# Residual and second-norm modulation moved from GpSimd to VectorE, with per-tile first-norm statistics and a new order of row loads, scatters, transposes and queries

A Trainium2 kernel in raw Bass, reviewed for correctness before it was run.

## The reference

~~~python
import numpy as np
import jax
import jax.numpy as jnp
def _softmax(x, axis=-1):
    return jax.nn.softmax(x, axis=axis)
def _gelu(x):
    return jax.nn.gelu(x, approximate=True)
def _silu(x):
    return jax.nn.silu(x)
def _sigmoid(x):
    return jax.nn.sigmoid(x)
def _layernorm(x, axis=-1, eps=1e-05):
    m = jnp.mean(x, axis=axis, keepdims=True)
    v = jnp.var(x, axis=axis, keepdims=True)
    return (x - m) / jnp.sqrt(v + eps)
def _scatter_add(tgt, idx, src, axis=0):
    return tgt.at[idx].add(src)
def _segment_sum(src, seg, n):
    return jax.ops.segment_sum(src, seg, n)
kernel_name = 'mk_adaln_d1_jaxref_r4_9c84b6'
def setup_inputs(seed: int=0):
    np.random.seed(seed)
    _w = jnp.asarray
    def _L0_attn_setup():
        import jax, jax.numpy as jnp
        import numpy as np
        ROPE_THETA = 10000.0
        def rope(t, rot_dim):
            S = t.shape[-2]
            half = rot_dim // 2
            inv_freq = 1.0 / ROPE_THETA ** (jnp.arange(0, rot_dim, 2, dtype=jnp.float32) / rot_dim)
            freqs = jnp.arange(S, dtype=jnp.float32)[:, None] * inv_freq[None, :]
            freqs = jnp.repeat(freqs, 2, axis=-1)
            cos, sin = (jnp.cos(freqs), jnp.sin(freqs))
            t_rot, t_pass = (t[..., :rot_dim], t[..., rot_dim:])
            x = t_rot.reshape(*t_rot.shape[:-1], half, 2)
            rh = jnp.stack([-x[..., 1], x[..., 0]], axis=-1).reshape(t_rot.shape)
            t_rot = t_rot * cos + rh * sin
            return jnp.concatenate([t_rot, t_pass], axis=-1)
        def feature_map(x):
            norm = jnp.sqrt(jnp.sum(x * x, axis=-1, keepdims=True))
            return x / jnp.maximum(norm, 1e-12)
        key = jax.random.key(seed)
        kx, kwi, kwo = jax.random.split(key, 3)
        B, S, D = (8, 1024, 512)
        scale = 0.02
        return {'X': jax.random.normal(kx, (B, S, D), dtype=jnp.float32), 'W_in': jax.random.normal(kwi, (3 * D, D), dtype=jnp.float32) * scale, 'b_in': jnp.zeros((3 * D,), dtype=jnp.float32), 'W_out': jax.random.normal(kwo, (D, D), dtype=jnp.float32) * scale, 'b_out': jnp.zeros((D,), dtype=jnp.float32)}
    _L0_attn_in = _L0_attn_setup()
    def _L0_ffn_setup():
        import jax, jax.numpy as jnp
        import numpy as np
        H = 512
        E = 64
        I = 128
        SI = 128
        TOP_K = 8
        B, T = (2, 128)
        key = jax.random.key(seed)
        ks = jax.random.split(key, 8)
        s = 0.02
        return {'h': jax.random.normal(ks[0], (B, T, H), jnp.float32), 'gate_w': jax.random.normal(ks[1], (E, H), jnp.float32) * s, 'gu_w': jax.random.normal(ks[2], (E, 2 * I, H), jnp.float32) * s, 'dp_w': jax.random.normal(ks[3], (E, H, I), jnp.float32) * s, 'sh_gate_w': jax.random.normal(ks[4], (SI, H), jnp.float32) * s, 'sh_up_w': jax.random.normal(ks[5], (SI, H), jnp.float32) * s, 'sh_down_w': jax.random.normal(ks[6], (H, SI), jnp.float32) * s, 'sh_gate1_w': jax.random.normal(ks[7], (1, H), jnp.float32) * s}
    _L0_ffn_in = _L0_ffn_setup()
    _L0_c = _w((lambda *s: np.random.randn(*s).astype(np.float32) * 0.05)(4, 512))
    _L0_wmod = _w((lambda *s: np.random.randn(*s).astype(np.float32) * 0.05)(512, 6 * 512) * 512 ** (-0.5))
    _d = {'L0_attn_X': _L0_attn_in['X'], 'L0_attn_W_in': _L0_attn_in['W_in'], 'L0_attn_b_in': _L0_attn_in['b_in'], 'L0_attn_W_out': _L0_attn_in['W_out'], 'L0_attn_b_out': _L0_attn_in['b_out'], 'L0_ffn_gate_w': _L0_ffn_in['gate_w'], 'L0_ffn_gu_w': _L0_ffn_in['gu_w'], 'L0_ffn_dp_w': _L0_ffn_in['dp_w'], 'L0_ffn_sh_gate_w': _L0_ffn_in['sh_gate_w'], 'L0_ffn_sh_up_w': _L0_ffn_in['sh_up_w'], 'L0_ffn_sh_down_w': _L0_ffn_in['sh_down_w'], 'L0_ffn_sh_gate1_w': _L0_ffn_in['sh_gate1_w'], 'L0_c': _L0_c, 'L0_wmod': _L0_wmod}
    _x0 = _d['L0_attn_X']
    _d['L0_attn_X'] = jax.random.normal(jax.random.fold_in(jax.random.key(seed), 1), (4, 512, 512), dtype=_x0.dtype)
    del _x0
    return _d
def reference(L0_attn_X, L0_attn_W_in, L0_attn_b_in, L0_attn_W_out, L0_attn_b_out, L0_ffn_gate_w, L0_ffn_gu_w, L0_ffn_dp_w, L0_ffn_sh_gate_w, L0_ffn_sh_up_w, L0_ffn_sh_down_w, L0_ffn_sh_gate1_w, L0_c, L0_wmod):
    def _L0_attn_ref(X, W_in, b_in, W_out, b_out):
        import jax, jax.numpy as jnp
        import numpy as np
        ROPE_THETA = 10000.0
        def rope(t, rot_dim):
            S = t.shape[-2]
            half = rot_dim // 2
            inv_freq = 1.0 / ROPE_THETA ** (jnp.arange(0, rot_dim, 2, dtype=jnp.float32) / rot_dim)
            freqs = jnp.arange(S, dtype=jnp.float32)[:, None] * inv_freq[None, :]
            freqs = jnp.repeat(freqs, 2, axis=-1)
            cos, sin = (jnp.cos(freqs), jnp.sin(freqs))
            t_rot, t_pass = (t[..., :rot_dim], t[..., rot_dim:])
            x = t_rot.reshape(*t_rot.shape[:-1], half, 2)
            rh = jnp.stack([-x[..., 1], x[..., 0]], axis=-1).reshape(t_rot.shape)
            t_rot = t_rot * cos + rh * sin
            return jnp.concatenate([t_rot, t_pass], axis=-1)
        def feature_map(x):
            norm = jnp.sqrt(jnp.sum(x * x, axis=-1, keepdims=True))
            return x / jnp.maximum(norm, 1e-12)
        D = X.shape[-1]
        QKV = jnp.einsum('bsd,ed->bse', X, W_in) + b_in
        Q, K, V = jnp.split(QKV, 3, axis=-1)
        rot_dim = D // 2
        Q = rope(Q, rot_dim)
        K = rope(K, rot_dim)
        A = jnp.sum(feature_map(K) * V, axis=-2)
        Y = A[:, None, :] * Q
        Y = jnp.einsum('bsd,ed->bse', Y, W_out) + b_out
        return Y + X
    def _L0_ffn_ref(h, gate_w, gu_w, dp_w, sh_gate_w, sh_up_w, sh_down_w, sh_gate1_w):
        import jax, jax.numpy as jnp
        import numpy as np
        H = 512
        E = 64
        I = 128
        SI = 128
        TOP_K = 8
        B, T = (2, 128)
        Bb, Tt, Hh = h.shape
        x = h.reshape(Bb * Tt, Hh)
        N = x.shape[0]
        logits = x @ gate_w.T
        topv, topi = jax.lax.top_k(logits, TOP_K)
        rw = jax.nn.softmax(topv.astype(jnp.float32), axis=-1).astype(x.dtype)
        W = jnp.zeros((N, E), x.dtype).at[jnp.arange(N)[:, None], topi].set(rw)
        gu = jnp.einsum('nh,eih->nei', x, gu_w)
        gate, up = (gu[..., :I], gu[..., I:])
        inter = jax.nn.silu(gate) * up
        inter_w = inter * W[:, :, None]
        out = jnp.einsum('nei,ehi->nh', inter_w, dp_w)
        sh_inter = jax.nn.silu(x @ sh_gate_w.T) * (x @ sh_up_w.T)
        sh_out = sh_inter @ sh_down_w.T
        sh_g = jax.nn.sigmoid(x @ sh_gate1_w.T)
        out = out + sh_g * sh_out
        return out.reshape(Bb, Tt, Hh)
    x = L0_attn_X
    mod = (_silu(L0_c) @ L0_wmod).reshape(L0_c.shape[0], 6, 1, -1)
    sa, ca, ga, sb, cb, gb = (mod[:, 0], mod[:, 1], mod[:, 2], mod[:, 3], mod[:, 4], mod[:, 5])
    ga = (2 * (ga >= 0) - 1) * jnp.maximum(jnp.abs(ga), 0.25)
    gb = (2 * (gb >= 0) - 1) * jnp.maximum(jnp.abs(gb), 0.25)
    h = _layernorm(x, axis=-1) * (1 + ca) + sa
    x = x + ga * _L0_attn_ref(h, L0_attn_W_in, L0_attn_b_in, L0_attn_W_out, L0_attn_b_out)
    h = _layernorm(x, axis=-1) * (1 + cb) + sb
    x = x + gb * _L0_ffn_ref(h, L0_ffn_gate_w, L0_ffn_gu_w, L0_ffn_dp_w, L0_ffn_sh_gate_w, L0_ffn_sh_up_w, L0_ffn_sh_down_w, L0_ffn_sh_gate1_w)
    return x
_drawn_inputs = setup_inputs
def setup_inputs(seed=0):
    import zlib
    import numpy as np
    out = dict(_drawn_inputs(seed))
    spreads = {'L0_attn_b_in': (0.0, 0.312), 'L0_attn_b_out': (0.0, 0.35)}
    factors = {'L0_ffn_gate_w': 8.0,
     'L0_ffn_gu_w': 8.0,
     'L0_ffn_dp_w': 8.0,
     'L0_ffn_sh_gate_w': 8.0,
     'L0_ffn_sh_up_w': 8.0,
     'L0_ffn_sh_down_w': 8.0,
     'L0_ffn_sh_gate1_w': 8.0}
    for name, (base, spread) in spreads.items():
        noise = np.random.default_rng([zlib.crc32(name.encode()), seed]).standard_normal(out[name].shape)
        drawn = base * np.exp(spread * noise) if base else spread * noise
        out[name] = jnp.asarray(drawn.astype(out[name].dtype))
    for name, factor in factors.items():
        out[name] = (out[name] * factor).astype(out[name].dtype)
    return out
~~~

## The kernel before

This version passed the check below.

Parts that the change does not touch are left out, as marked.

~~~python
from contextlib import ExitStack
import numpy as np
import concourse.bass as bass
from concourse import mybir
ALU = mybir.AluOpType
ACT = mybir.ActivationFunctionType
F32 = mybir.dt.float32
BF16 = mybir.dt.bfloat16
I32 = mybir.dt.int32
U32 = mybir.dt.uint32
P = 128
BATCH = 4
SEQ = 512
D = 512
KC = D // P
TPB = SEQ // P
TOKENS = BATCH * SEQ
TILES = TOKENS // P
ROT = D // 2
HALF = ROT // 2
EXPERTS = 64
TOPK = 8
INNER = 128
EV = EXPERTS + 1
GU = 2 * INNER
WROW = KC * GU + D
WSLOTS = 4
SLOT_COLS = TOKENS // P
PAIRS = TOKENS * TOPK
XW = D + EXPERTS
EXPERT_TILES = TOKENS * TOPK // P + EXPERTS
PLAN = EXPERT_TILES + 8
ROUND = 8
AHEAD = 7
YBUFS = 4
ROUNDS = EXPERT_TILES // ROUND
assert AHEAD <= ROUND == PLAN - EXPERT_TILES
DUMMY_COL = EV * SLOT_COLS
BACK = 5
EARLY = 2
LATE = TOPK - EARLY
BY_PE = 4
NMOD = 6
LN_EPS = 1e-5
NEG = -3.0e38
ROOT_GUESS = 1.8348545e-20
C_ID, C_TRI, C_TRI65, C_FLAT = 0, 128, 256, 256 + EV
CONSTS = C_FLAT + PLAN
class Tally:
    def __init__(self, sem, start=0):
        self.sem, self.start, self.n = sem, start, 0
    def mark(self, ins):
        ins.then_inc(self.sem, 1)
        self.n += 1
        return self.start + self.n
def build(nc, x_in, w_in, b_col, b_row, w_out, b_out, gates, experts, c_t, w_mod, tables, rope_rows,
          rope_cols, out):
    slots = nc.dram_tensor("slot_table", [P * EXPERTS * SLOT_COLS, 1], I32)
    h2_rows = nc.dram_tensor("h2_rows", [TOKENS, XW], F32)
    y_rows = nc.dram_tensor("y_rows", [PAIRS, D], F32)
    h2t_kept = nc.dram_tensor("h2t_kept", [P, KC * SEQ], F32)
    mod_rows = nc.dram_tensor("mod_rows", [BATCH, NMOD * D], F32)
    ctx = ExitStack()
    with ctx:
        def sb(name, shape, dt=F32):
            return ctx.enter_context(nc.sbuf_tensor(name, shape, dt))
        def sem(name):
            return ctx.enter_context(nc.semaphore(name))
        x = sb("x", [P, TILES * D])
        front = sb("front", [P, KC * NMOD * D])
        region = [front[:, i * KC * D:(i + 1) * KC * D] for i in range(NMOD)]
        wmod = [region[i].rearrange("p (k d) -> p k d", k=KC) for i in (0, 3, 4, 1, 2, 5)]
        hT = region[0].rearrange("p (k s) -> p k s", k=KC)
        qT = region[1].rearrange("p (k s) -> p k s", k=KC)
        woa = region[2].rearrange("p (k s) -> p k s", k=KC)
        kv = region[3].rearrange("p (i d) -> p i d", i=TPB)
        kb, vb, rope_t, pool_t = (region[4][:, i * D:(i + 1) * D] for i in range(4))
        rope_q = [region[5][:, D:2 * D], region[5][:, 2 * D:3 * D]]
        shared_out = region[5][:, 3 * D:4 * D]
        shared_w = sb("shared_w", [P, WROW])
        shared_act = sb("shared_act", [P, SEQ])
        shared_inter = sb("shared_inter", [P, SEQ])
        square_junk = shared_act[:, :]
        wqkv = sb("wqkv", [P, KC * 3 * D])
        win = wqkv[:, :].rearrange("p (k e) -> p k e", k=KC)
        wo = sb("wo", [P, KC, D])
# ... lines 87 to 103 left out
        tbl = sb("tbl", [P, DUMMY_COL + 1], I32)
        pair = sb("pair", [P, TILES, TOPK], I32)
        first_row = sb("first_row", [P, EXPERTS], I32)
        bqc = sb("bqc", [P, KC])
        cT = sb("cT", [P, KC * BATCH])
        silu_c = sb("silu_c", [P, KC * BATCH])
        firstc = sb("firstc", [P, 2 * KC * BATCH])
        secondc = sb("secondc", [P, 2 * KC * BATCH])
        stats = sb("stats", [P, TPB, 6])
        mean_var = sb("mean_var", [P, TPB, 2])
        rstd = sb("rstd", [P, TPB])
        shift = sb("shift", [P, TPB])
        stats2 = sb("stats2", [P, TPB, 6])
        mean_var2 = sb("mean_var2", [P, TPB, 2])
        rstd2 = sb("rstd2", [P, TPB])
        shift2 = sb("shift2", [P, TPB])
        ksq = sb("ksq", [P, TPB])
        krn = sb("krn", [P, TPB])
        var = sb("var", [P, 3, TPB])
        corr = sb("corr", [P, 3, TPB])
        asum = sb("asum", [P, KC])
        logit = sb("logit", [P, TPB, EV])
        topv = sb("topv", [P, TPB, TOPK])
        ntop = sb("ntop", [P, TPB])
        replaced = sb("replaced", [P, TPB, EXPERTS])
# ... lines 129 to 181 left out
        bank = [ctx.enter_context(nc.psum_tensor(f"bank{i}", [P, 512], F32)) for i in range(8)]
# ... lines 183 to 301 left out
        y_view = y_rows[:, :].rearrange("(g p k) d -> g p k d", p=P, k=TOPK)
        def x_at(g):
            return x[:, bass.ds(g * D, D)]
        def mod_row(m, b):
            return mod_rows[b, m * D:(m + 1) * D].unsqueeze(0).to_broadcast([P, D])
        def apart(eng):
            eng.nop(nofuse=True)
        FIRST_TURN = (3, 5, 6, 7)
        LAST = BATCH - 1
        KEPT, HELD = 1, 2
# ... lines 312 to 316 left out
        HT = TPB // 2
        def finish_h2(eng, b, tiles=range(TPB)):
            eng.wait_ge(s_rows_b, 32 * (b + 1))
            eng.wait_ge(s_tpC, KC * (b + 1))
# ... lines 321 to 328 left out
        def _(sp):
# ... lines 330 to 350 left out
            def load_rows_a(b):
                for m in range(3):
                    sp.dma_start(rows_a[:, m, :], mod_row(m, b)).then_inc(s_rows_a, 16)
            def load_rows_b(b):
                for m in range(2):
# ... lines 356 to 366 left out
            for b in range(2, BATCH):
                sp.dma_start(x_tiles[:, b * TPB:(b + 1) * TPB, :], x_view[b]).then_inc(s_xrest, 16)
            store_rows(1)
            load_rows_b(0)
            for b in range(BATCH):
                sp.dma_start(rows_g[:, b, :], mod_row(5, b)).then_inc(s_rows_g, 16)
            sp.dma_start(shared_w[:, :], experts[0]).then_inc(s_shw, 16)
            sp.wait_ge(s_fill, 3)
            sp.dma_start(slots[:, :].rearrange("(p c) w -> p (c w)", p=P), tbl[:, 0:EXPERTS * SLOT_COLS]).then_inc(s_prefill, 16)
            def next_rows_a(b):
                sp.wait_ge(s_woa, KC * b)
                sp.wait_ge(s_res, TPB * b)
                load_rows_a(b)
            for b in range(BATCH):
                if b + 1 < BATCH:
                    next_rows_a(b + 1)
                if b == KEPT:
                    sp.wait_ge(s_h2T, KC * (KEPT + 1))
                    sp.dma_start(h2t_kept[:, :], h2T[:, :, :].rearrange("p c s -> p (c s)")).then_inc(s_kept, 16)
                if b == LAST:
                    sp.wait_ge(s_q, KC * BATCH)
                    sp.wait_ge(s_kept, 16)
                    sp.dma_start(hT.rearrange("p c s -> p (c s)"), h2t_kept[:, :]).then_inc(s_again, 16)
                sp.wait_ge(s_h2, TPB * (b + 1))
                sp.dma_start(h2_view[b], h2[:, :, :]).then_inc(s_h2w, 16)
                sp.wait_ge(s_wt, b + 1)
                sp.dma_start(w_view[b], wtok[:, :, :]).then_inc(s_ww, 16)
                if b + 1 < BATCH:
                    load_rows_b(b + 1)
            def load_w(e):
                slot = (e & (WSLOTS - 1)) * WROW
                sp.dma_start(wqkv[:, bass.ds(slot, WROW)], experts[bass.ds(e, 1)].rearrange("o p w -> (o p) w")).then_inc(s_w, 16)
            for e in range(1, WSLOTS + 1):
# ... lines 400 to 402 left out
            for done in s_scat:
                sp.wait_ge(done, 16 * TOPK * TILES // 2)
            for i in range(4):
                n = EXPERTS * SLOT_COLS // 4
# ... lines 407 to 417 left out
            for k in range(EARLY):
                e = sp.value_load(far_e[k:k + 1, 0:1], min_val=1, max_val=EXPERTS)
                tiles = sp.value_load(cum_i[0:1, bass.ds(e, 1)], min_val=1, max_val=EXPERT_TILES)
                for landed in s_sc:
                    sp.wait_ge(landed, ((tiles + (YBUFS - 1)) >> (YBUFS.bit_length() - 1)) * 16)
                    apart(sp)
                for g in range(TILES):
                    sp.dma_start(early[k][g], y_view[g, :, TOPK - 1 - k, :]).then_inc(s_early[k], 16)
            sp.wait_ge(s_w, 16 * EXPERTS)
            used = rounds_used(sp)
            for landed in s_sc:
                sp.wait_ge(landed, used * (16 * ROUND // YBUFS))
            apart(sp)
            def read_back(g):
# ... lines 432 to 434 left out
            for g in range(BACK):
                read_back(g)
            for g in range(TILES):
                sp.wait_ge(s_fo, g + 1)
                if g + BACK < TILES:
                    read_back(g + BACK)
                sp.dma_start(out_view[:, g:g + 1, :], x_tiles[:, g:g + 1, :]).then_inc(s_out, 16)
            sp.wait_ge(s_out, 16 * TILES)
        @block.gpsimd
        def _(pool):
            pool.iota(tbl[:, :], pattern=[[0, DUMMY_COL + 1]], base=PAIRS, channel_multiplier=0).then_inc(s_fill, 1)
            pool.iota(pair[:, :, :], pattern=[[P * TOPK, TILES], [1, TOPK]], base=0, channel_multiplier=TOPK).then_inc(s_fill, 1)
            pool.iota(first_row[:, :], pattern=[[TOKENS, EXPERTS]], base=0, channel_multiplier=0).then_inc(s_fill, 1)
            PRES = 2 * TPB
            def residual(b, tiles=range(TPB)):
                for i in tiles:
                    t = Tally(s_pres, PRES * b + 2 * i)
                    g = x_at(b * TPB + i)
                    pool.wait_ge(s_rows_a, 48 * (b + 1))
                    pool.wait_ge(s_xn, TPB * b + i + 1)
                    if i:
                        pool.wait_ge(s_res, TPB * b + i)
                    elif b:
                        pool.wait_ge(s_res, TPB * b)
                    apart(pool)
                    a = t.mark(pool.tensor_tensor(pool_t, xn[:, i, :], rows_a[:, 1, :], ALU.mult))
                    c = t.mark(pool.tensor_tensor(g, g, rows_a[:, 2, :], ALU.add))
                    pool.wait_ge(s_pres, c)
                    apart(pool)
                    pool.tensor_tensor(g, g, pool_t, ALU.add).then_inc(s_res, 1)
            def scatter(b, first, last):
                pool.wait_ge(s_place, b + 1)
                for n in range(first, last):
                    i, k = n // TOPK, n % TOPK
                    if b == LAST and n == HT * TOPK:
                        pool.wait_ge(s_place, b + 2)
                    pool.indirect_dma_start(
                        out=slots[:, :], out_offset=bass.IndirectOffsetOnAxis(ap=place[b % 2][:, i, k:k + 1], axis=0),
                        in_=pair[:, b * TPB + i, k:k + 1], in_offset=None).then_inc(s_scat[b % 2], 16)
            def landed(b, n):
                pool.wait_ge(s_scat[b % 2], 16 * (TOPK * TPB * (b // 2) + n))
            residual(0)
            head = 12
            for b in range(BATCH):
                if b + 1 < BATCH:
                    for i in range(TPB):
                        residual(b + 1, [i])
                        if b:
                            scatter(b - 1, head + 3 * i, head + 3 * i + 3)
                    for i in range(TPB):
                        finish_h2(pool, b, [i])
                        if b:
                            scatter(b - 1, 2 * head + 2 * i, 2 * head + 2 * i + 2)
                    if b == 0:
                        pool.wait_ge(s_prefill, 16)
                        pool.wait_ge(s_fill, 3)
                    if b + 1 < LAST:
                        scatter(b, 0, head)
                    else:
                        scatter(b, 0, head // 2)
                        landed(b, head // 2)
                        scatter(b, head // 2, head)
                else:
                    for n in range(head, TOPK * TPB, 5):
                        landed(b - 1, n)
                        scatter(b - 1, n, n + 5)
                    scatter(b, 0, TOPK * TPB)
            pool.wait_ge(s_tbl[0], 16)
            pool.wait_ge(s_plan, 2)
            pool.wait_ge(s_h2w, 16 * BATCH)
            pool.wait_ge(s_ww, 16 * BATCH)
            pool.wait_ge(s_o, TPB * BATCH)
            pool.wait_ge(s_shg, KEPT + 1)
            def gather(t, s):
                if not (isinstance(t, int) and t < ROUND):
                    pool.wait_ge(s_T, t - ROUND + 1)
                    pool.wait_ge(s_wgt, t - ROUND + 1)
                apart(pool)
                pool.indirect_dma_start(
                    out=xg[s], out_offset=None, in_=h2_rows[:, :],
# ... lines 515 to 540 left out
            for k in range(EARLY):
                pool.wait_ge(s_early[k], 16 * TILES)
            for g in range(TILES):
                pool.tensor_tensor(early[0][g], early[0][g], early[1][g], ALU.add).then_inc(s_esum, 1)
        @block.scalar
        def _(sc):
            sc.wait_ge(s_cT, 16)
            sc.activation(silu_c[:, :], cT[:, :], ACT.Silu).then_inc(s_silu, 1)
            def norm1(b):
                sc.wait_ge(s_mv, b + 1)
                if b:
                    sc.wait_ge(s_tpA, KC * b)
                    sc.wait_ge(s_res, TPB * b)
                for i in range(TPB):
                    sc.activation(xn[:, i, :], x_at(b * TPB + i), ACT.Identity, bias=shift[:, i:i + 1],
                                  scale=rstd[:, i:i + 1]).then_inc(s_xn, 1)
            def turned_h(b, part=range(KC)):
                sc.wait_ge(s_modv, 1)
                if b:
                    sc.wait_ge(s_q, KC * b)
                for c in part:
                    sc.wait_ge(s_tpA, KC * b + c + 1)
                    at = c * BATCH + b
                    sc.activation(hT[:, c, :], bank[c % 2 if b else FIRST_TURN[c]][:, :], ACT.Identity, bias=firstc[:, at:at + 1],
                                  scale=firstc[:, KC * BATCH + at:KC * BATCH + at + 1]).then_inc(s_hT, 1)
            def key_norms(b, tiles=range(TPB)):
                for i in tiles:
                    sc.wait_ge(s_kro, TPB * b + i + 1)
                    if i == 0 and b:
                        sc.wait_ge(s_rn, b)
                    if i == 0 and b == 2:
                        sc.wait_ge(s_shi, 1)
                    if i or b:
                        sc.wait_ge(s_ksq, TPB * b + i)
                    sc.activation(square_junk, kb, ACT.Square, accum_out=ksq[:, i:i + 1]).then_inc(s_ksq, 1)
            def take_q(b, part=range(KC)):
                if b:
# ... lines 578 to 580 left out
                for c in part:
                    sc.wait_ge(s_q, KC * b + c + 1)
                    sc.activation(qT[:, c, :], bank[4 + c % 2][:, :], ACT.Identity,
                                  bias=bqc[:, c:c + 1]).then_inc(s_qT, 1)
            def norm2(b):
                if b:
                    sc.wait_ge(s_h2w, 16 * b)
                sc.wait_ge(s_mv2, b + 1)
                for i in range(TPB):
                    sc.activation(h2[:, i, :], x_at(b * TPB + i), ACT.Identity, bias=shift2[:, i:i + 1],
                                  scale=rstd2[:, i:i + 1]).then_inc(s_xn2, 1)
            def turned_h2(b, part=range(KC)):
                if b == HELD:
# ... lines 594 to 598 left out
                for c in part:
                    sc.wait_ge(s_tpC, KC * b + c + 1)
                    at = c * BATCH + b
                    sc.activation(h2T[:, c, :], bank[c % 2][:, :], ACT.Identity, scale=secondc[:, at:at + 1],
                                  bias=secondc[:, KC * BATCH + at:KC * BATCH + at + 1]).then_inc(s_h2T, 1)
            def norm2_half(b, j):
                if j == 0:
                    sc.wait_ge(s_h2w, 16 * b)
                sc.wait_ge(s_mv2, b + 1 + j)
                for i in range(HT * j, HT * j + HT):
                    sc.activation(h2[:, i, :], x_at(b * TPB + i), ACT.Identity, bias=shift2[:, i:i + 1],
                                  scale=rstd2[:, i:i + 1]).then_inc(s_xn2, 1)
            def turned_h2_half(b, j):
                sc.wait_ge(s_res, TPB * BATCH)
                for c in range(KC):
                    sc.wait_ge(s_tpC, KC * b + 2 * j + c // 2 + 1)
                    at = c * BATCH + b
                    sc.activation(xn[:, c, HT * P * j:HT * P * (j + 1)],
                                  bank[c // 2][:, HT * P * (c % 2):HT * P * (c % 2 + 1)], ACT.Identity,
                                  scale=secondc[:, at:at + 1],
                                  bias=secondc[:, KC * BATCH + at:KC * BATCH + at + 1]).then_inc(s_h2T, 1)
            def exponents(b):
                if b:
                    sc.wait_ge(s_wt, b)
                sc.wait_ge(s_top, b + 1)
                for i in range(TPB):
                    sc.activation(etop[:, i, :], logit[:, i, 1:EV], ACT.Exp, bias=ntop[:, i:i + 1]).then_inc(s_ex, 1)
                if b:
                    sc.wait_ge(s_gate, b)
                sc.activation(esh[:, :], logit[:, :, 0], ACT.Exp, scale=-1.0).then_inc(s_ex, 1)
            def shared_silu(b):
                sc.wait_ge(s_shg, b + 1)
                if b == KEPT:
                    sc.wait_ge(s_shi, 1)
                sc.wait_ge(s_ksq, TPB * (2 if b == 0 else BATCH))
                sc.activation(act_of[b], bank[gate_banks[b]][:, :], ACT.Silu).then_inc(s_shs, 1)
            norm1(0)
# ... lines 636 to 699 left out
        def _(ve):
            def step(t, ins):
                ve.wait_ge(t.sem, t.mark(ins))
            t0 = Tally(s_v)
            ve.memset(ones_bf[:, :], 1.0).then_inc(s_cst, 1)
            ve.memset(ones1[:, :], 1.0).then_inc(s_cst, 1)
            ve.memset(mask[:, :, 0:1], 1.0).then_inc(s_cst, 1)
            ve.memset(seen[:, TPB, :], 0.0).then_inc(s_cst, 1)
            def one_over_root(t, n, to, last, cols=slice(0, TPB)):
                step(t, ve.tensor_scalar(to.bitcast(I32), var[:, n, cols].bitcast(I32), 1, 0x7fffffff,
                                         ALU.logical_shift_right, ALU.bitwise_xor))
                step(t, ve.tensor_scalar(to, to, ROOT_GUESS, None, ALU.mult))
                for i in range(3):
                    step(t, ve.scalar_tensor_tensor(out=corr[:, n, cols], in0=to, scalar=-0.5, in1=to, op0=ALU.mult, op1=ALU.mult))
                    step(t, ve.tensor_tensor(corr[:, n, cols], corr[:, n, cols], var[:, n, cols], ALU.mult))
                    done = ve.scalar_tensor_tensor(out=to, in0=corr[:, n, cols], scalar=1.5, in1=to, op0=ALU.add, op1=ALU.mult)
                    if last is None or i < 2:
                        step(t, done)
                    else:
                        done.then_inc(last, 1)
            def stats1(b):
                t = Tally(s_vl, (2 * TPB + 12) * b)
                if b:
                    ve.wait_ge(s_xn, TPB * b)
                    ve.wait_ge(s_mv, b)
                for i in range(TPB):
                    a = t.mark(ve.bn_stats(stats[:, i, :], x_at(b * TPB + i)))
                for i in range(TPB):
                    ve.wait_ge(s_vl, a - TPB + 1 + i)
                    apart(ve)
                    c = t.mark(ve.bn_aggr(mean_var[:, i, :], stats[:, i, :]))
                ve.wait_ge(s_vl, c)
                step(t, ve.tensor_scalar(var[:, 0, :], mean_var[:, :, 1], LN_EPS, None, ALU.add))
                one_over_root(t, 0, rstd[:, :], None)
                ve.scalar_tensor_tensor(out=shift[:, :], in0=mean_var[:, :, 0], scalar=-1.0, in1=rstd[:, :],
                                        op0=ALU.mult, op1=ALU.mult).then_inc(s_mv, 1)
            ve.wait_ge(s_x0, 16)
            stats1(0)
            ve.wait_ge(s_const, 16)
            ve.tensor_copy(tri_bf[:, :], const[:, C_TRI:C_TRI + P]).then_inc(s_cst, 1)
            ve.wait_ge(s_mod, 2)
            t0.mark(ve.tensor_copy(first[0], mod_bank[0]))
            step(t0, ve.tensor_scalar(first[1], mod_bank[1], 1.0, None, ALU.add))
            ve.nop().then_inc(s_first, 1)
            ve.wait_ge(s_modT, 1)
            ve.tensor_copy(firstc[:, :], bank[2][:, 0:2 * KC * BATCH]).then_inc(s_modv, 1)
# ... lines 746 to 759 left out
            VA = TPB * 6 + 11
            VQ = 4 + 1
            def keys_values(b, tiles=range(TPB)):
                for i in tiles:
                    t = Tally(s_va, VA * b + 6 * i)
# ... lines 765 to 780 left out
                    if i == 0 and b:
                        ve.wait_ge(s_as, b)
                    ve.tensor_tensor(kv[:, i, :], kb, vb, ALU.mult).then_inc(s_kvp, 1)
            def key_roots(b):
                t = Tally(s_va, VA * b + 6 * TPB)
# ... lines 786 to 811 left out
            def weigh_w_out(b):
                t = Tally(s_vq, VQ * b + VQ - 1)
                ve.wait_ge(s_as, b + 1)
                ve.wait_ge(s_rows_a, 48 * (b + 1))
                if b:
                    ve.wait_ge(s_woa, KC * b)
# ... lines 818 to 820 left out
                for k in range(KC):
                    ve.scalar_tensor_tensor(out=woa[:, k, :], in0=wo[:, k, :], scalar=asum[:, k:k + 1],
                                            in1=rows_a[:, 0, :], op0=ALU.mult, op1=ALU.mult).then_inc(s_woa, 1)
            VD = 5 + TPB
            def spots(b, at, t):
# ... lines 826 to 829 left out
            def places(b):
                t = Tally(s_vd, VD * b)
                flat = lambda a: a[:, :, :].rearrange("p i e -> p (i e)")
                ve.wait_ge(s_rk, TPB * (b + 1))
                ve.wait_ge(s_fill, 3)
                step(t, ve.tensor_copy(rank_i[:, :, :], bank[6][:, 8:8 + TPB * EV].rearrange("p (i e) -> p i e", e=EV)[:, :, 1:EV]))
                ve.nop().then_inc(s_rd, 1)
# ... lines 837 to 844 left out
                if b >= 2:
                    ve.wait_ge(s_scat[b % 2], 16 * TOPK * TPB * (b // 2))
                spots(b, slice(0, TPB), t)
                assert t.n == VD, t.n
# ... lines 849 to 861 left out
            VB = 3 * TPB + 12
            def add_x(b, i, t=None):
# ... lines 864 to 868 left out
                ve.wait_ge(s_o, TPB * b + i + 1)
                ve.wait_ge(s_res, TPB * b + i + 1)
                step(t, ve.tensor_tensor(g, bank[4 + i % 2][:, :], g, ALU.add))
                ve.nop().then_inc(s_or, 1)
# ... lines 873 to 888 left out
            def choose_half(b, j, t):
                at = slice(HT * j, HT * j + HT)
                if j == 0:
# ... lines 892 to 894 left out
                    step(t, ve.tensor_copy(seen[:, 0, :], seen[:, TPB, :]))
                ve.wait_ge(s_g, TPB * b + HT * (j + 1))
                step(t, ve.tensor_copy(logit[:, at, :].rearrange("p i e -> p (i e)"),
                                       bank[7][:, HT * j * EV:HT * (j + 1) * EV]))
# ... lines 899 to 910 left out
            def places_half(b, j, t):
                at = slice(HT * j, HT * j + HT)
                ve.wait_ge(s_rk, TPB * b + HT * (j + 1))
                if j == 0:
                    ve.wait_ge(s_scat[b % 2], 16 * TOPK * TPB * (b // 2))
                step(t, ve.tensor_copy(rank_i[:, at, :],
                                       bank[6][:, 8:8 + TPB * EV].rearrange("p (i e) -> p i e", e=EV)[:, at, 1:EV]))
# ... lines 918 to 928 left out
            VC = 3 + 3 * TPB
# ... lines 930 to 951 left out
            def shared_inner(b):
# ... lines 953 to 955 left out
                ve.tensor_tensor(inter_of[b], bank[gate_banks[b] + 1][:, :], act_of[b], ALU.mult).then_inc(s_shi, 1)
            def shared_sum(b, tiles=range(TPB)):
                ve.wait_ge(s_rows_g, 16 * BATCH)
                for i in tiles:
                    g = b * TPB + i
                    ve.wait_ge(s_shd, g + 1)
                    if g:
                        ve.wait_ge(s_shx, g)
                    ve.scalar_tensor_tensor(out=shared_out, in0=bank[down_banks[b][i]][:, :], scalar=gate_sh[:, g:g + 1],
                                            in1=rows_g[:, b, :], op0=ALU.mult, op1=ALU.mult).then_inc(s_sht, 1)
                    ve.wait_ge(s_sht, g + 1)
                    ve.tensor_tensor(x_at(g), x_at(g), shared_out, ALU.add).then_inc(s_shx, 1)
            ve.wait_ge(s_att, 16 * 3)
            keys_values(0)
            key_roots(0)
            ve.wait_ge(s_x1, 16)
            stats1(1)
            away_from_zero(5, modr[1][:, 2, :])
            t0.mark(ve.tensor_scalar(modr[1][:, 0, :], mod_bank[4], 1.0, None, ALU.add))
            step(t0, ve.tensor_copy(modr[1][:, 1, :], mod_bank[3]))
            ve.nop().then_inc(s_modr, 1)
            ve.wait_ge(s_late, 16 * 4)
            rope_queries(0)
            take_sums(0)
            ve.wait_ge(s_modT, 2)
            ve.tensor_copy(secondc[:, :], bank[0][:, 0:2 * KC * BATCH]).then_inc(s_modv, 1)
            weigh_w_out(0)
            ve.wait_ge(s_xrest, 16 * (BATCH - 2))
            for b in range(BATCH):
                if b + 1 < BATCH:
                    for i in range(TPB):
                        add_x(b, i)
                        if b == 1:
                            shared_sum(0, range(i, i + 1))
                    roots2(b)
                    keys_values(b + 1, range(0, 2))
                    choose(b)
                    keys_values(b + 1, range(2, 3))
                    places(b)
                    keys_values(b + 1, range(3, 4))
                    key_roots(b + 1)
                    weights(b)
                    rope_queries(b + 1)
                    if b + 2 < BATCH:
                        stats1(b + 2)
                    take_sums(b + 1)
                    weigh_w_out(b + 1)
                    if b == 0:
                        shared_inner(0)
                else:
                    tb, tc, td = Tally(s_vb, VB * b), Tally(s_vc, VC * b), Tally(s_vd, VD * b)
                    add_x(b, 0, tb)
                    add_x(b, 1, tb)
                    roots2_half(b, 0, tb)
                    add_x(b, 2, tb)
                    add_x(b, 3, tb)
                    roots2_half(b, 1, tb)
# ... lines 1013 to 1027 left out
                    for k in range(EARLY):
                        ve.max(far[:, k, :], ktop[:, :, TOPK - 1 - k]).then_inc(s_far, 1)
                    ve.wait_ge(s_cum, 1)
                    step(t0, ve.tensor_copy(cum[:, :], bank[6][0:EV, 1:2]))
# ... lines 1032 to 1099 left out
            for g in range(TILES):
# ... lines 1101 to 1107 left out
                step(tf, ve.tensor_tensor(part[:, 4, :], part[:, 4, :], rows_g[:, g // TPB, :], ALU.mult))
                ve.tensor_tensor(x_at(g), x_at(g), part[:, 4, :], ALU.add).then_inc(s_fo, 1)
        @block.tensor
        def _(pe):
# ... lines 1112 to 1124 left out
            for c in range(KC):
                for i in range(TPB):
                    if c == 0:
                        pe.wait_ge(s_xn, i + 1)
                    mm = pe.transpose(bank[FIRST_TURN[c]][:, i * P:(i + 1) * P], xn[:, i, c * P:(c + 1) * P], ident)
                mm.then_inc(s_tpA, 1)
# ... lines 1131 to 1136 left out
            modulate(2)
            def turn_h(b, part=range(KC)):
                for c in part:
                    if c < 2 and b >= 2:
# ... lines 1141 to 1145 left out
                    for i in range(TPB):
                        if c == 0:
                            pe.wait_ge(s_xn, TPB * b + i + 1)
                        mm = pe.transpose(bank[c % 2][:, i * P:(i + 1) * P], xn[:, i, c * P:(c + 1) * P], ident)
                    mm.then_inc(s_tpA, 1)
            def keys_values(b, *groups):
# ... lines 1152 to 1154 left out
                for i, j in groups or [(i, j) for i in range(TPB) for j in range(2)]:
# ... lines 1156 to 1160 left out
                    mm.then_inc(s_kv, 1)
            def queries(b, part=range(KC)):
                for c in part:
                    if c < 2 and b:
# ... lines 1165 to 1170 left out
                    mm.then_inc(s_q, 1)
            def sum_keys(b):
                pe.wait_ge(s_rn, b + 1)
                pe.wait_ge(s_kvp, TPB * (b + 1))
# ... lines 1175 to 1178 left out
                mm.then_inc(s_ar, 1)
            def turn_sums(b):
                pe.wait_ge(s_arow, b + 1)
                pe.wait_ge(s_cst, 2)
# ... lines 1183 to 1221 left out
            def turn_h2_half(b, j):
                pe.wait_ge(s_xn2, TPB * b + HT * (j + 1))
                pe.wait_ge(s_hT, KC * BATCH)
                pe.wait_ge(s_h2T, KC * b + KC * j)
# ... lines 1226 to 1231 left out
            def score_half(b, j):
# ... lines 1233 to 1235 left out
                for i in range(HT * j, HT * j + HT):
# ... lines 1237 to 1239 left out
                    mm.then_inc(s_g, 1)
            def shared_gate_up(b, halves=range(2)):
                pe.wait_ge(s_shw, 16)
                if b == KEPT:
# ... lines 1244 to 1246 left out
                if b == HELD:
                    pe.wait_ge(s_or, TPB * BATCH)
                pe.wait_ge(s_kvr, 2 * TPB * (2 if b == 0 else BATCH))
                if b == KEPT:
                    pe.wait_ge(s_sht, TPB)
# ... lines 1252 to 1256 left out
                if j == 1:
                    mm.then_inc(s_shg, 1)
            def shared_down(b, tiles=range(TPB)):
                pe.wait_ge(s_shi, b + 1)
                for i in tiles:
# ... lines 1262 to 1270 left out
                    pe.matmul(bank[down_banks[b][i]][:, :], inter_of[b][:, i * P:(i + 1) * P], shared_w[:, KC * GU:WROW],
                              start=True, stop=True).then_inc(s_shd, 1)
            def rank(b, tiles=range(TPB)):
                pe.wait_ge(s_woa, KC * (b + 1))
                if b:
# ... lines 1276 to 1288 left out
            pe.wait_ge(s_win[0], 16)
            queries(0, range(0, 3))
            pe.wait_ge(s_modr, 2)
            sum_keys(0)
            queries(0, range(3, KC))
            for m in range(2):
                for c in range(KC):
                    at = (m * KC + c) * BATCH
                    mm = pe.transpose(bank[0][:, at:at + BATCH], modr[1][:, m, c * P:(c + 1) * P], ident[0:BATCH, 0:BATCH])
            mm.then_inc(s_modT, 1)
            turn_sums(0)
            pe.wait_ge(s_modv, 2)
            turn_h(1)
            pe.wait_ge(s_late, 16 * 4)
            pe.wait_ge(s_cst, 5)
            for b in range(BATCH):
                for i in range(TPB):
                    project(b, i)
                    if b == 1:
                        shared_down(0, range(i, i + 1))
                if b == LAST:
                    turn_h2_half(b, 0)
                    score_half(b, 0)
                    turn_h2_half(b, 1)
                    rank(b, range(0, HT))
                    score_half(b, 1)
                    rank(b, range(HT, TPB))
                else:
                    keys_values(b + 1, (0, 0), (0, 1), (1, 0))
                    turn_h2(b, range(0, 2))
                    keys_values(b + 1, (1, 1))
                    turn_h2(b, range(2, KC))
                    keys_values(b + 1, (2, 0))
                    score(b)
                    keys_values(b + 1, (2, 1), (3, 0))
                    rank(b)
                    keys_values(b + 1, (3, 1))
                    if b == 0:
                        queries(1)
                        sum_keys(1)
                        shared_gate_up(0, range(0, 1))
                        turn_sums(1)
                        turn_h(2, range(0, 2))
                        shared_gate_up(0, range(1, 2))
                        turn_h(2, range(2, KC))
                    else:
                        queries(b + 1, range(0, 3))
                        sum_keys(b + 1)
                        queries(b + 1, range(3, KC))
                        turn_sums(b + 1)
                        if b + 2 < BATCH:
                            turn_h(b + 2)
            shared_gate_up(KEPT)
            pe.wait_ge(s_rd, BATCH)
            pe.matmul(bank[6][0:EV, 0:1], seen[:, TPB, :], ones_bf[:, 0:1], start=True, stop=True).then_inc(s_cnt, 1)
            shared_gate_up(HELD, range(0, 1))
            pe.wait_ge(s_ntile, 1)
            pe.matmul(bank[6][0:EV, 1:2], const[0:EV, C_TRI65:C_TRI65 + EV], tiles_f[:, :], start=True, stop=True)
            pe.matmul(bank[6][0:1, 8:8 + EV], tiles_f[:, :], const[0:EV, C_TRI65:C_TRI65 + EV],
                      start=True, stop=True).then_inc(s_cum, 1)
            shared_gate_up(HELD, range(1, 2))
            pe.wait_ge(s_past, 1)
            pe.matmul(bank[7][0:1, 0:PLAN], col_step[:, :], past[:, :], start=True, stop=True)
# ... lines 1352 to 1408 left out
            pe.wait_ge(s_plan, 2)
            pe.wait_ge(s_shx, TILES)
            turn(0, 0, 0)
            turn(1, 0, 1)
# ... lines 1413 to 1465 left out
def kernel(**inputs):
# ... lines 1467 to 1470 left out
    for name, a in _layout(inputs).items():
        arrays[f"in_{name}"] = a
        args.append(nc.dram_tensor(f"in_{name}", a.shape, mybir.dt.from_np(a.dtype), kind="ExternalInput").ap())
    out = nc.dram_tensor("out_dram", (TOKENS, D), F32, kind="ExternalOutput").ap()
# ... lines 1475 to 1478 left out
~~~

## The change

The first-norm residual and the finishing of `h2` leave GpSimd for VectorE, so in its loop over batches GpSimd only scatters routing slots. The residual becomes two fused instructions that rebuild x from its normalised copy, `(rows_a[1] + std) * xn + mean + rows_a[2]`. This needs `std` and a statistics column for every tile instead of every batch. With those columns kept apart, statistics can run earlier, and TensorE's turns and queries are re-ordered to fill its waits.

~~~diff
--- before.py
+++ after.py
@@ -73,9 +73,9 @@
         hT = region[0].rearrange("p (k s) -> p k s", k=KC)
         qT = region[1].rearrange("p (k s) -> p k s", k=KC)
         woa = region[2].rearrange("p (k s) -> p k s", k=KC)
         kv = region[3].rearrange("p (i d) -> p i d", i=TPB)
-        kb, vb, rope_t, pool_t = (region[4][:, i * D:(i + 1) * D] for i in range(4))
+        kb, vb, rope_t, res_t = (region[4][:, i * D:(i + 1) * D] for i in range(4))
         rope_q = [region[5][:, D:2 * D], region[5][:, 2 * D:3 * D]]
         shared_out = region[5][:, 3 * D:4 * D]
         shared_w = sb("shared_w", [P, WROW])
         shared_act = sb("shared_act", [P, SEQ])
@@ -109,11 +109,12 @@
         silu_c = sb("silu_c", [P, KC * BATCH])
         firstc = sb("firstc", [P, 2 * KC * BATCH])
         secondc = sb("secondc", [P, 2 * KC * BATCH])
         stats = sb("stats", [P, TPB, 6])
-        mean_var = sb("mean_var", [P, TPB, 2])
-        rstd = sb("rstd", [P, TPB])
-        shift = sb("shift", [P, TPB])
+        mean_var = sb("mean_var", [P, TILES, 2])
+        rstd = sb("rstd", [P, TILES])
+        shift = sb("shift", [P, TILES])
+        std = sb("std", [P, TILES])
         stats2 = sb("stats2", [P, TPB, 6])
         mean_var2 = sb("mean_var2", [P, TPB, 2])
         rstd2 = sb("rstd2", [P, TPB])
         shift2 = sb("shift2", [P, TPB])
@@ -376,18 +377,19 @@
             def next_rows_a(b):
                 sp.wait_ge(s_woa, KC * b)
                 sp.wait_ge(s_res, TPB * b)
                 load_rows_a(b)
+            next_rows_a(1)
             for b in range(BATCH):
-                if b + 1 < BATCH:
-                    next_rows_a(b + 1)
                 if b == KEPT:
                     sp.wait_ge(s_h2T, KC * (KEPT + 1))
                     sp.dma_start(h2t_kept[:, :], h2T[:, :, :].rearrange("p c s -> p (c s)")).then_inc(s_kept, 16)
                 if b == LAST:
                     sp.wait_ge(s_q, KC * BATCH)
                     sp.wait_ge(s_kept, 16)
                     sp.dma_start(hT.rearrange("p c s -> p (c s)"), h2t_kept[:, :]).then_inc(s_again, 16)
+                if b + 2 < BATCH:
+                    next_rows_a(b + 2)
                 sp.wait_ge(s_h2, TPB * (b + 1))
                 sp.dma_start(h2_view[b], h2[:, :, :]).then_inc(s_h2w, 16)
                 sp.wait_ge(s_wt, b + 1)
                 sp.dma_start(w_view[b], wtok[:, :, :]).then_inc(s_ww, 16)
@@ -444,25 +446,8 @@
         def _(pool):
             pool.iota(tbl[:, :], pattern=[[0, DUMMY_COL + 1]], base=PAIRS, channel_multiplier=0).then_inc(s_fill, 1)
             pool.iota(pair[:, :, :], pattern=[[P * TOPK, TILES], [1, TOPK]], base=0, channel_multiplier=TOPK).then_inc(s_fill, 1)
             pool.iota(first_row[:, :], pattern=[[TOKENS, EXPERTS]], base=0, channel_multiplier=0).then_inc(s_fill, 1)
-            PRES = 2 * TPB
-            def residual(b, tiles=range(TPB)):
-                for i in tiles:
-                    t = Tally(s_pres, PRES * b + 2 * i)
-                    g = x_at(b * TPB + i)
-                    pool.wait_ge(s_rows_a, 48 * (b + 1))
-                    pool.wait_ge(s_xn, TPB * b + i + 1)
-                    if i:
-                        pool.wait_ge(s_res, TPB * b + i)
-                    elif b:
-                        pool.wait_ge(s_res, TPB * b)
-                    apart(pool)
-                    a = t.mark(pool.tensor_tensor(pool_t, xn[:, i, :], rows_a[:, 1, :], ALU.mult))
-                    c = t.mark(pool.tensor_tensor(g, g, rows_a[:, 2, :], ALU.add))
-                    pool.wait_ge(s_pres, c)
-                    apart(pool)
-                    pool.tensor_tensor(g, g, pool_t, ALU.add).then_inc(s_res, 1)
             def scatter(b, first, last):
                 pool.wait_ge(s_place, b + 1)
                 for n in range(first, last):
                     i, k = n // TOPK, n % TOPK
@@ -472,34 +457,15 @@
                         out=slots[:, :], out_offset=bass.IndirectOffsetOnAxis(ap=place[b % 2][:, i, k:k + 1], axis=0),
                         in_=pair[:, b * TPB + i, k:k + 1], in_offset=None).then_inc(s_scat[b % 2], 16)
             def landed(b, n):
                 pool.wait_ge(s_scat[b % 2], 16 * (TOPK * TPB * (b // 2) + n))
-            residual(0)
-            head = 12
-            for b in range(BATCH):
-                if b + 1 < BATCH:
-                    for i in range(TPB):
-                        residual(b + 1, [i])
-                        if b:
-                            scatter(b - 1, head + 3 * i, head + 3 * i + 3)
-                    for i in range(TPB):
-                        finish_h2(pool, b, [i])
-                        if b:
-                            scatter(b - 1, 2 * head + 2 * i, 2 * head + 2 * i + 2)
-                    if b == 0:
-                        pool.wait_ge(s_prefill, 16)
-                        pool.wait_ge(s_fill, 3)
-                    if b + 1 < LAST:
-                        scatter(b, 0, head)
-                    else:
-                        scatter(b, 0, head // 2)
-                        landed(b, head // 2)
-                        scatter(b, head // 2, head)
-                else:
-                    for n in range(head, TOPK * TPB, 5):
-                        landed(b - 1, n)
-                        scatter(b - 1, n, n + 5)
-                    scatter(b, 0, TOPK * TPB)
+            pool.wait_ge(s_prefill, 16)
+            pool.wait_ge(s_fill, 3)
+            for b in range(BATCH - 1):
+                for n in range(0, TOPK * TPB, TOPK):
+                    scatter(b, n, n + TOPK)
+                    landed(b, n + TOPK)
+            scatter(LAST, 0, TOPK * TPB)
             pool.wait_ge(s_tbl[0], 16)
             pool.wait_ge(s_plan, 2)
             pool.wait_ge(s_h2w, 16 * BATCH)
             pool.wait_ge(s_ww, 16 * BATCH)
@@ -551,10 +517,10 @@
                 if b:
                     sc.wait_ge(s_tpA, KC * b)
                     sc.wait_ge(s_res, TPB * b)
                 for i in range(TPB):
-                    sc.activation(xn[:, i, :], x_at(b * TPB + i), ACT.Identity, bias=shift[:, i:i + 1],
-                                  scale=rstd[:, i:i + 1]).then_inc(s_xn, 1)
+                    sc.activation(xn[:, i, :], x_at(b * TPB + i), ACT.Identity, bias=shift[:, b * TPB + i:b * TPB + i + 1],
+                                  scale=rstd[:, b * TPB + i:b * TPB + i + 1]).then_inc(s_xn, 1)
             def turned_h(b, part=range(KC)):
                 sc.wait_ge(s_modv, 1)
                 if b:
                     sc.wait_ge(s_q, KC * b)
@@ -717,23 +683,36 @@
                         step(t, done)
                     else:
                         done.then_inc(last, 1)
             def stats1(b):
-                t = Tally(s_vl, (2 * TPB + 12) * b)
-                if b:
-                    ve.wait_ge(s_xn, TPB * b)
+                t = Tally(s_vl, (2 * TPB + 13) * b)
+                at = slice(b * TPB, (b + 1) * TPB)
+                if b:
                     ve.wait_ge(s_mv, b)
                 for i in range(TPB):
                     a = t.mark(ve.bn_stats(stats[:, i, :], x_at(b * TPB + i)))
                 for i in range(TPB):
                     ve.wait_ge(s_vl, a - TPB + 1 + i)
                     apart(ve)
-                    c = t.mark(ve.bn_aggr(mean_var[:, i, :], stats[:, i, :]))
+                    c = t.mark(ve.bn_aggr(mean_var[:, b * TPB + i, :], stats[:, i, :]))
                 ve.wait_ge(s_vl, c)
-                step(t, ve.tensor_scalar(var[:, 0, :], mean_var[:, :, 1], LN_EPS, None, ALU.add))
-                one_over_root(t, 0, rstd[:, :], None)
-                ve.scalar_tensor_tensor(out=shift[:, :], in0=mean_var[:, :, 0], scalar=-1.0, in1=rstd[:, :],
+                step(t, ve.tensor_scalar(var[:, 0, :], mean_var[:, at, 1], LN_EPS, None, ALU.add))
+                one_over_root(t, 0, rstd[:, at], None)
+                step(t, ve.tensor_tensor(std[:, at], var[:, 0, :], rstd[:, at], ALU.mult))
+                ve.scalar_tensor_tensor(out=shift[:, at], in0=mean_var[:, at, 0], scalar=-1.0, in1=rstd[:, at],
                                         op0=ALU.mult, op1=ALU.mult).then_inc(s_mv, 1)
+            def residual(b, tiles=range(TPB)):
+                for i in tiles:
+                    g = b * TPB + i
+                    ve.wait_ge(s_rows_a, 48 * (b + 1))
+                    ve.wait_ge(s_xn, g + 1)
+                    if g:
+                        ve.wait_ge(s_res, g)
+                    ve.scalar_tensor_tensor(out=res_t, in0=rows_a[:, 1, :], scalar=std[:, g:g + 1], in1=xn[:, i, :],
+                                            op0=ALU.add, op1=ALU.mult).then_inc(s_pres, 1)
+                    ve.wait_ge(s_pres, g + 1)
+                    ve.scalar_tensor_tensor(out=x_at(g), in0=res_t, scalar=mean_var[:, g, 0:1], in1=rows_a[:, 2, :],
+                                            op0=ALU.add, op1=ALU.add).then_inc(s_res, 1)
             ve.wait_ge(s_x0, 16)
             stats1(0)
             ve.wait_ge(s_const, 16)
             ve.tensor_copy(tri_bf[:, :], const[:, C_TRI:C_TRI + P]).then_inc(s_cst, 1)
@@ -967,8 +946,9 @@
                     ve.tensor_tensor(x_at(g), x_at(g), shared_out, ALU.add).then_inc(s_shx, 1)
             ve.wait_ge(s_att, 16 * 3)
             keys_values(0)
             key_roots(0)
+            residual(0)
             ve.wait_ge(s_x1, 16)
             stats1(1)
             away_from_zero(5, modr[1][:, 2, :])
             t0.mark(ve.tensor_scalar(modr[1][:, 0, :], mod_bank[4], 1.0, None, ALU.add))
@@ -978,29 +958,35 @@
             rope_queries(0)
             take_sums(0)
             ve.wait_ge(s_modT, 2)
             ve.tensor_copy(secondc[:, :], bank[0][:, 0:2 * KC * BATCH]).then_inc(s_modv, 1)
+            ve.wait_ge(s_xrest, 16 * (BATCH - 2))
+            stats1(2)
             weigh_w_out(0)
-            ve.wait_ge(s_xrest, 16 * (BATCH - 2))
             for b in range(BATCH):
                 if b + 1 < BATCH:
                     for i in range(TPB):
                         add_x(b, i)
                         if b == 1:
                             shared_sum(0, range(i, i + 1))
+                        if i + 1 < TPB:
+                            residual(b + 1, range(i, i + 1))
                     roots2(b)
                     keys_values(b + 1, range(0, 2))
+                    residual(b + 1, range(TPB - 1, TPB))
+                    if b == 0:
+                        stats1(LAST)
                     choose(b)
                     keys_values(b + 1, range(2, 3))
                     places(b)
                     keys_values(b + 1, range(3, 4))
                     key_roots(b + 1)
                     weights(b)
                     rope_queries(b + 1)
-                    if b + 2 < BATCH:
-                        stats1(b + 2)
                     take_sums(b + 1)
+                    finish_h2(ve, b, range(0, HT))
                     weigh_w_out(b + 1)
+                    finish_h2(ve, b, range(HT, TPB))
                     if b == 0:
                         shared_inner(0)
                 else:
                     tb, tc, td = Tally(s_vb, VB * b), Tally(s_vc, VC * b), Tally(s_vd, VD * b)
@@ -1297,14 +1283,16 @@
                     mm = pe.transpose(bank[0][:, at:at + BATCH], modr[1][:, m, c * P:(c + 1) * P], ident[0:BATCH, 0:BATCH])
             mm.then_inc(s_modT, 1)
             turn_sums(0)
             pe.wait_ge(s_modv, 2)
-            turn_h(1)
+            turn_h(1, range(0, 2))
             pe.wait_ge(s_late, 16 * 4)
             pe.wait_ge(s_cst, 5)
             for b in range(BATCH):
                 for i in range(TPB):
                     project(b, i)
+                    if i == 0 and b + 1 < BATCH:
+                        turn_h(b + 1, range(2, KC))
                     if b == 1:
                         shared_down(0, range(i, i + 1))
                 if b == LAST:
                     turn_h2_half(b, 0)
@@ -1322,23 +1310,17 @@
                     score(b)
                     keys_values(b + 1, (2, 1), (3, 0))
                     rank(b)
                     keys_values(b + 1, (3, 1))
+                    queries(b + 1, range(0, 2))
+                    sum_keys(b + 1)
+                    queries(b + 1, range(2, 3))
+                    turn_sums(b + 1)
+                    queries(b + 1, range(3, KC))
                     if b == 0:
-                        queries(1)
-                        sum_keys(1)
-                        shared_gate_up(0, range(0, 1))
-                        turn_sums(1)
-                        turn_h(2, range(0, 2))
-                        shared_gate_up(0, range(1, 2))
-                        turn_h(2, range(2, KC))
-                    else:
-                        queries(b + 1, range(0, 3))
-                        sum_keys(b + 1)
-                        queries(b + 1, range(3, KC))
-                        turn_sums(b + 1)
-                        if b + 2 < BATCH:
-                            turn_h(b + 2)
+                        shared_gate_up(0)
+                    if b + 2 < BATCH:
+                        turn_h(b + 2, range(0, 2))
             shared_gate_up(KEPT)
             pe.wait_ge(s_rd, BATCH)
             pe.matmul(bank[6][0:EV, 0:1], seen[:, TPB, :], ones_bf[:, 0:1], start=True, stop=True).then_inc(s_cnt, 1)
             shared_gate_up(HELD, range(0, 1))
~~~

## The check

The check is the build for the chip, then a run in the instruction-level simulator with its race detector on. The run must end, and the outputs must be finite and agree with the reference within bounds. The ways it can end:

A. it passes
B. a data race: two accesses to the same memory (SBUF, PSUM or DRAM) that nothing orders, a PSUM bank conflict among them
C. a semaphore race: a wait that different increments can meet, or an increment or clear that is not ordered with a wait and can change what the wait sees
D. deadlock or hang: instructions wait on each other for ever, whether the build finds the cycle, the simulator stops, or the run times out
E. NaN or inf turns up in an output or on the way
F. wrong values: finite, but they differ from the reference by more than the check allows
G. a read of memory that was never written or still holds another tile's data, or an access out of bounds
H. the build refuses the kernel: no space, an operand or instruction that the hardware rules do not allow, or a check of the builder such as low-precision accumulation
I. the chip stops the program with an error

## The review, before the run

**Residual arithmetic.** Before, the value was `x + xn*r1 + r2`. Now `res_t = (r1 + std)*xn`, then `(res_t + mean) + r2`. `std = var*rstd` is sqrt(var+eps), and `xn*std + mean` gives x back to a few fp32 ulps. A top-k flip from that is improbable.

**`xn`, `res_t`, `x`, `rows_a`.**
- The first instruction waits `s_xn >= g+1`, so ScalarE has already read x and written `xn`.
- It also waits `s_res >= g`, so the previous reader of `res_t` is done. The second instruction waits `s_pres >= g+1`.
- `norm1(b)` waits `s_res, TPB*b` and `s_tpA, KC*b` before it overwrites `xn`. This still covers the transposes for c = 2, 3 that now run later.
- `next_rows_a(b)` waits for `s_woa` and `s_res`, the only readers of `rows_a`.
- `res_t` shares region[4] with `wmod[2]`. VectorE reaches it only after `keys_values(0)`, which already writes that region.

**Statistics.** Marks per call are 4 + 4 + 1 + 11 + 1 = 21 = `2*TPB + 13`. Calls run in order 0, 1, 2, 3. `stats` is protected by `s_mv, b`. ScalarE reads its own columns of `rstd` and `shift` while later columns are written. Dropping the `s_xn` wait is therefore safe.

**SP order.**
- `next_rows_a(2)` now precedes the h2 store of batch 0. It needs `weigh_w_out(1)` and `residual(1)`, both in VectorE's trip 0.
- `weigh_w_out(1)` follows only the first half of `finish_h2(0)`, which needs `rows_b(0)`, loaded before the loop.
- The second half of `finish_h2(0)` then releases `s_h2`. The store and `load_rows_b(1)` follow.
- `norm2(1)` needs `s_h2w` 16, which comes from there. Trip 1 repeats the pattern for `rows_a(3)`, with no cycle.
- `residual(0)` needs `rows_a(0)`, whose load lies before `store_rows(1)`. It therefore does not depend on the later `s_modr`.

**GpSimd.** Every `landed(b, n + TOPK)` equals what has been issued on that semaphore. For b = 2 it is 16*(32 + n + 8) on `s_scat[0]`. `places(2)` waits for 512 on `s_scat[0]`, and the LAST half waits for 512 on `s_scat[1]`. Both come from scatters queued earlier. `s_prefill` and `s_fill` still precede the first scatter. The tail gathers are ordered behind VectorE through `s_plan`, `s_o` and `s_h2w`.

**PSUM.** Banks 0 and 1 keep the sequence `turn_h(1)`, `turn_h2(0)`, `turn_h(2)`, and so on, so the counter waits inside keep their meaning. All of `turn_h(2)` still precedes `shared_down(0, 0)`. `shared_gate_up(0)` now follows `turn_sums(1)`, which is at least as safe for any bank the key sums use.

**ScalarE blocked in `turned_h(b+1)`.** Its c = 2 now needs `project(b, 0)`, hence the queries and `woa` of batch b. VectorE likely reaches `weigh_w_out(b)` without later ScalarE work. `take_q(b)` would have to precede `turned_h(b+1)` on ScalarE, which is the natural order.

**Least trusted place.** `turn_sums(b + 1)` now precedes `queries(b + 1, range(3, KC))`.
- `turn_sums` waits on `s_arow` from `take_sums(b+1)`. On VectorE that follows `weights(b)` and `rope_queries(b+1)`.
- If `rope_queries` waited for all four `s_qT` chunks, or if ScalarE ran `exponents(b)` after the whole of `take_q(b+1)`, the engines would wait on each other for ever.
- ROT is 256, so only chunks 0 and 1 are rotated and a wait on two chunks is expected. `choose(b)` comes well before the queries, so exponents should come first on ScalarE.
- Those bodies are not shown, so this suspicion is narrowed rather than closed.

**Space and shapes.** About 256 more bytes per partition are needed. `[P,1]` scalars and sliced bitcasts already appear in this kernel. `finish_h2` takes its engine and its tiles as arguments, and GpSimd already called it with part of the tiles.

Chances: A 75%, B 5%, C 2%, D 11%, E 1%, F 3%, G 1%, H 2%, I 0%.

Forecast: A

## The result

The version passed the check.

## An earlier try

An earlier version of this change failed with a data race:

~~~text
RaceCondition: Single-core race (core 0)
WRITE(front) without proper synchronization with prior op READ(front) which is DVE instruction #80, but this WRITE is only synchronized with DVE instructions through #79.
Prior Instruction I-2232 : DVE TensorScalarPtr wait:S[s_pres]>=1 out=[dt.float32@x_set:[[8192, 128], [1, 512]]] in=[dt.float32@front_set+9728:[[12288, 128], [1, 512]], dt.float32@mean_var_set:[[32, 128], [1, 1]], dt.float32@rows_a_set+1024:[[1536, 128], [1, 512]]] op0=AluOpType.add reverse0=False op1=AluOpType.add reverse1=False apply_transpose=False is_tensor_scalar_addr=False is_scalar_tensor_tensor=True is_tensor_tensor_scan=False negate_second_output=False  update:S[s_res]++1
Current Instruction I-2235 : DVE TensorScalarPtr wait:S[s_xn]>=2 out=[dt.float32@front_set+9728:[[12288, 128], [1, 512]]] in=[dt.float32@rows_a_set+512:[[1536, 128], [1, 512]], dt.float32@std_set+1:[[16, 128], [1, 1]], dt.float32@xn_set+512:[[2048, 128], [1, 512]]] op0=AluOpType.add reverse0=False op1=AluOpType.mult reverse1=False apply_transpose=False is_tensor_scalar_addr=False is_scalar_tensor_tensor=True is_tensor_tensor_scan=False negate_second_output=False  update:S[s_pres]++1
~~~

From that version to this one:

~~~diff
--- before.py
+++ after.py
@@ -699,18 +699,20 @@
                 one_over_root(t, 0, rstd[:, at], None)
                 step(t, ve.tensor_tensor(std[:, at], var[:, 0, :], rstd[:, at], ALU.mult))
                 ve.scalar_tensor_tensor(out=shift[:, at], in0=mean_var[:, at, 0], scalar=-1.0, in1=rstd[:, at],
                                         op0=ALU.mult, op1=ALU.mult).then_inc(s_mv, 1)
             def residual(b, tiles=range(TPB)):
                 for i in tiles:
                     g = b * TPB + i
                     ve.wait_ge(s_rows_a, 48 * (b + 1))
                     ve.wait_ge(s_xn, g + 1)
+                    if g:
+                        ve.wait_ge(s_res, g)
                     ve.scalar_tensor_tensor(out=res_t, in0=rows_a[:, 1, :], scalar=std[:, g:g + 1], in1=xn[:, i, :],
                                             op0=ALU.add, op1=ALU.mult).then_inc(s_pres, 1)
                     ve.wait_ge(s_pres, g + 1)
                     ve.scalar_tensor_tensor(out=x_at(g), in0=res_t, scalar=mean_var[:, g, 0:1], in1=rows_a[:, 2, :],
                                             op0=ALU.add, op1=ALU.add).then_inc(s_res, 1)
             ve.wait_ge(s_x0, 16)
             stats1(0)
             ve.wait_ge(s_const, 16)
             ve.tensor_copy(tri_bf[:, :], const[:, C_TRI:C_TRI + P]).then_inc(s_cst, 1)
~~~

## Why

**`res_t`, settled by the earlier try.** One scratch strip serves all 16 tiles. It begins at 4·2048 + 3·512 = 9728 in `front`, which is the offset in the race message.
- The prior instruction waits `s_pres>=1` and reads `mean_var` at column 0. With `s_pres, g + 1` that is the second instruction of g = 0, which reads `res_t`.
- The current instruction waits `s_xn>=2` and reads `std_set+1`. That is the first instruction of g = 1, which overwrites `res_t`.
- The last wait shown that covers VectorE's own work was on `s_pres`, which proves that g = 0's product was written. It says nothing of the sum that reads it, hence "only synchronized with DVE instructions through #79".

Program order on one engine did not satisfy the detector. The repair is `if g: ve.wait_ge(s_res, g)`: `s_res` rises once per tile, on the reader itself. A wait of `TPB*b` would leave tiles 1 to 3 of batch 0, which run back to back, as they were in the earlier try. A wait of `g + 1` would hang, because its increment sits two instructions later in the same queue. Neither variant was run.

**Statistics columns.** `stats1(LAST)` runs in VectorE's trip 0, while `residual(2)` runs in trip 1 and still reads `std` and `mean_var` for tiles 8 to 11. The `[P, TILES, ...]` shapes keep them alive. With the old `[P, TPB]` shapes batch 3 would have replaced them (not run). The same shapes make it safe to drop `ve.wait_ge(s_xn, TPB * b)`.

**Tally.** One `stats1` marks 4 + 4 + 1 + 11 + 1 = 21, matching `(2 * TPB + 13) * b`. With 12 left in place, batch 1 would start its count at 20 against a real 21, so each of its `s_vl` waits could be met one instruction early (not run).

**`xn`, `x`, `rows_a`.** `residual` waits `s_xn, g + 1`, so ScalarE has finished reading that x tile. ScalarE in turn waited on `s_mv`, which follows `bn_stats`. `norm1` waits `s_tpA, KC * b` and `s_res, TPB * b` before it reuses `xn`, and this covers the transposes that now run later. `next_rows_a` waits on both readers of `rows_a`.

**SP order.** `next_rows_a(2)` now stands ahead of the batch 0 `h2` store. It waits for `s_woa` 8 and `s_res` 8, both from VectorE's trip 0. In the code shown of trip 0, the SP loads that VectorE waits for on the way there are `rows_b(0)` and `rows_a(1)`, and both come earlier on SP. Had something ahead of `weigh_w_out(1)` needed `rows_b(1)` or the `h2` store, which follow on SP, both queues would have stopped (not run).

**Scatters.** `landed(b, n + TOPK)` asks for what has been issued: 512 at the end of b = 0 and b = 1, and 1024 at the end of b = 2. SP's later wait on `s_scat` is 16·8·16/2 = 1024 for each semaphore.

**TensorE order.** `turn_sums(b + 1)` comes before `queries(b + 1, range(3, KC))`. By its name and place, `take_sums(b + 1)` feeds `turn_sums`, and on VectorE it follows `rope_queries(b + 1)`. If rope needed chunk 3, `turn_sums` would wait on VectorE, and VectorE on queries placed after `turn_sums`. The run ended, so no such need exists.

**Numerics.** `std = var * rstd` uses the variance with epsilon included, so `xn * std + mean` returns x up to rounding. The comparison with the reference passed.

**Not settled.** Most of ScalarE's call order, the rest of `finish_h2` after its first waits, and the bodies of `rope_queries` and `take_sums` are left out, so for them the pass is the evidence. No run removes any of the other waits.

## On a chip

No run on a chip is shown, so timing and rounding there are open. The Trainium skill page "VectorE: DVE Perf Modes" reports stale same-engine reads when a read directly follows an unsynchronised write; the `res_t` handoff carries the `s_pres` wait against that. The page gives no such measurement for a write after a read, so what the earlier version would have done on a chip is unknown.

## The review in hindsight

The review was right, and the deciding step was this: "It also waits `s_res >= g`, so the previous reader of `res_t` is done." The guarded wait it rests on is all that the earlier try lacked, and without it the detector stopped the run. The review tied the buffer to its last reader on the same engine, and did not treat VectorE's own order as enough.

Its counts hold when redone: 21 marks per `stats1`, 512 for both `places` waits, and 256 more bytes per partition. It put its doubt in a sensible place, `turn_sums` ahead of the last query chunk, and said that the bodies deciding it were not shown. The finished run closes that doubt.

One real weakness: "which is the natural order" rests ScalarE's sequence of `take_q` and `turned_h` on expectation alone, and is worded with less reserve than the other open place. A second point was left out: the per-tile columns are needed because `residual(2)` runs a trip after `stats1(LAST)`. The review justified them only by ScalarE's reads of `rstd` and `shift`.

## What to carry to other kernels

When two-step work with one scratch buffer moves to another engine or is fused, look for two waits per trip: one on the writer before the read, and one on the last reader before the next write. The race detector can demand the second even when both instructions sit in one engine's queue, as the earlier try showed. A wait that proves the producer finished does not cover the consumer; the increment has to sit on the consumer or on an engine instruction that completes after it, or an explicit drain has to follow the consumer.
